# A change to a kernel

A Trainium2 kernel in raw Bass. Each change is traced through the code before it is run; then its result is given, and at the end why.

## The inputs

From the reference program:

~~~python
kernel_name = 'mk_flamingo_gated_d1_seqx_r4_59f3fa'
~~~

The reference program's inputs, by name, type and shape:

~~~text
x: float32 [4, 512, 512]
ctx_512: float32 [4, 512, 128]
g_xattn: float32 [1]
g_ffn: float32 [1]
L0_xattn_W_k: float32 [128, 128]
L0_xattn_b_k: float32 [128]
L0_xattn_ln_gamma: float32 [512]
L0_xattn_ln_beta: float32 [512]
L0_ffn_gate_w: float32 [512, 32]
L0_ffn_e_bias: float32 [32]
L0_ffn_Wu: float32 [32, 512, 256]
L0_ffn_Wd: float32 [32, 256, 512]
L0_ffn_Wsu: float32 [512, 1024]
L0_ffn_Wsd: float32 [1024, 512]
~~~

## The kernel

This version passes the check below. Parts that the changes do not touch are left out, as marked.

~~~python
from contextlib import ExitStack
import concourse.bass as bass
from concourse import mybir
P = 128
N_BATCH, SEQ, H = 4, 512, 512
DC = 128
TPB = SEQ // P
NT = N_BATCH * TPB
HB = H // P
E, INNER = 32, 256
IB = INNER // P
SI = 1024
SB = SI // P
TOPK, GROUPS, TOP_GROUPS, SCALE = 4, 4, 2, 2.5
EG = E // GROUPS
UNROLL = 4
N_TILES = -(-((NT * P * TOPK + E * (P - 1)) // P) // UNROLL) * UNROLL
W_SLOTS = 4
FAR = -1.0e30
def block_kernel(nc, x, ctx_in, g_xattn, g_ffn, w_k, b_k, ln_gamma, ln_beta,
                 gate_w, e_bias, w_up, w_down, w_sh_up, w_sh_down, out):
    f32, i32, u32 = mybir.dt.float32, mybir.dt.int32, mybir.dt.uint32
    f16, bf16 = mybir.dt.float16, mybir.dt.bfloat16
    ALU, ACT, AX = mybir.AluOpType, mybir.ActivationFunctionType, mybir.AxisListType
    ds = bass.ds
    with ExitStack() as stack:
        def sb(name, shape, dt=f32):
            return stack.enter_context(nc.sbuf_tensor(name, shape, dt))
        def bank(name):
            return stack.enter_context(nc.psum_tensor(name, [P, 512], f32))
        def sem(name):
            return stack.enter_context(nc.semaphore(name))
        h_dram = nc.dram_tensor("h_rows", (NT * P, H), f32).ap()
        y_dram = nc.dram_tensor("y_rows", (N_TILES * P, H), f32).ap()
        X = sb("X", [P, NT, H])
        X2 = X[:, :, :].rearrange("p t n -> p (t n)")
        HR = sb("HR", [P, TPB, H])
# ... lines 38 to 48 left out
        rel = sb("rel", [P, 2, SEQ])
        act = sb("act", [P, 2, SEQ])
        lgT = sb("lgT", [E, SEQ])
        LG = sb("LG", [P, NT, E])
# ... lines 53 to 61 left out
        mhalf = sb("mhalf", [P, TPB])
# ... lines 63 to 83 left out
        w4 = sb("w4", [P, NT * TOPK])
# ... lines 85 to 87 left out
        tend = sb("tend", [P, E])
# ... lines 89 to 91 left out
        s4i = sb("s4i", [P, NT * TOPK], u32)
        sp_i = sb("sp_i", [P, 2, NT * TOPK], u32)
        sp_f = sb("sp_f", [P, 2, NT * TOPK])
        eid = sb("eid", [P, 4])
        eid_i = sb("eid_i", [P, 2], i32)
        tab = sb("tab", [1, 2 * P], i32)
        done_tab = sb("done_tab", [1, E], i32)
        selA = sb("selA", [P, 2, TOPK, P], f16)
        selB = sb("selB", [P, 2, TOPK, N_TILES], f16)
        idx_g = sb("idx_g", [P, N_TILES], u32)
        idx_now = sb("idx_now", [P, UNROLL], u32)
        wu = sb("wu", [P, W_SLOTS, HB, INNER])
        wd = sb("wd", [P, W_SLOTS, IB, H])
        wu2 = wu[:, :, :, :].rearrange("p s h n -> p (s h n)")
        wd2 = wd[:, :, :, :].rearrange("p s h n -> p (s h n)")
        with ExitStack() as attention:
            def at(name, shape):
                return attention.enter_context(nc.sbuf_tensor(name, shape, f32))
            ctx_b = at("ctx_b", [P, TPB, DC])
            ctxT = at("ctxT", [DC, SEQ])
            kvT = at("kvT", [DC, SEQ])
            kv = at("kv", [P, TPB, DC])
            PS = at("PS", [P, TPB, SEQ])
            pT = at("pT", [P, TPB, SEQ])
            outT = at("outT", [DC, SEQ])
            t1 = at("t1", [P, 2, SEQ])
            t2 = at("t2", [P, 2, SEQ])
            ex = at("ex", [P, 2, SEQ])
            gam = at("gam", [P, SEQ])
            bet = at("bet", [P, SEQ])
        xg = sb("xg", [P, UNROLL, H])
        xgT = sb("xgT", [P, 2, HB, P])
        erel = sb("erel", [P, 2, INNER])
        eact = sb("eact", [P, 2, INNER])
        eactT = sb("eactT", [P, 2, IB, P])
        yb = sb("yb", [P, UNROLL, H])
        with ExitStack() as routing:
            tmp = routing.enter_context(nc.sbuf_tensor("tmp", [P, NT, TOPK, E], f32))
            oneh = routing.enter_context(nc.sbuf_tensor("oneh", [P, NT, TOPK, E], f32))
        yg = sb("yg", [P, 2, TOPK, H])
        yidx = sb("yidx", [P, 2, TOPK], u32)
        T = [bank("T0"), bank("T1")]
        U = [bank("U0"), bank("U1")]
        D = [bank("D0"), bank("D1"), bank("D2"), bank("D3")]
        names = """d_small d_x d_ctx d_w d_h d_out
            pool_c pool_r pool_idx pool_cidx
            dve_v dve_p dve_kv dve_pT dve_z dve_e dve_x1 dve_h dve_act dve_sh dve_hT dve_lg dve_ch
            dve_M dve_slot dve_tab dve_sel dve_cr dve_tabT dve_idx dve_eact dve_eT dve_y dve_out dve_cmb
            act_c act_ctxT act_kvT act_pT act_outT act_sim act_e act_r act_hT act_lgT act_sc act_xT act_er
            pe_wk pe_ctxT pe_kvT pe_kv pe_pT pe_outT pe_sim pe_up pe_down pe_hT pe_lgT pe_lg pe_rank
            pe_sel pe_tab pe_ix pe_xT pe_eu pe_eT pe_ed
            sp_w""".split()
        s = {n: sem(n) for n in names}
        d_wt = [sem(f"d_wt{i}") for i in range(W_SLOTS)]
        d_xg = [sem(f"d_xg{i}") for i in range(UNROLL)]
        d_y = [sem(f"d_y{i}") for i in range(UNROLL)]
        d_yg = [sem(f"d_yg{i}") for i in range(2)]
        def wait(eng, name, n):
            eng.wait_ge(s[name], n)
        def wait_first(eng, name, n):
            eng.wait_ge(s["pool_c"], 1)
            eng.wait_ge(s[name], n)
        gate_v = sb("gate_v", [P, 1])
        gate_p = sb("gate_p", [1, 1])
        def gate_pool(pool, name, n):
            wait(pool, name, n)
            pool.tensor_tensor(gate_p[:, :], mhalf[0:1, 0:1], mhalf[0:1, 0:1], ALU.add)
        blk = stack.enter_context(nc.Block())
        @blk.sync
        def _(sp):
# ... lines 162 to 188 left out
            def load(e, slot):
                sp.dma_start(wu[:, slot, :, :], wu_rows[:, ds(e * HB, HB), :]).then_inc(d_wt[slot], 16)
                sp.dma_start(wd[:, slot, :, :], wd_rows[:, ds(e * IB, IB), :]).then_inc(d_wt[slot], 16)
            for e in range(W_SLOTS):
                load(e, e)
            for e in range(W_SLOTS - 1):
                sp.wait_ge(d_wt[e], 32)
                sp.sem_inc(s["sp_w"], 1)
            wait(sp, "dve_tab", 2)
            with sp.Fori(W_SLOTS, E - W_SLOTS + 1, W_SLOTS) as i:
                for j in range(W_SLOTS):
                    free_at = sp.value_load(done_tab[0:1, ds(i + (j - W_SLOTS), 1)], min_val=1, max_val=N_TILES + 1)
# ... lines 201 to 204 left out
                    sp.sem_inc(s["sp_w"], 1)
            sp.wait_ge(d_wt[W_SLOTS - 1], 32 * (E // W_SLOTS))
            sp.sem_inc(s["sp_w"], 1)
            out_rows = out.rearrange("b (t p) n -> p (b t) n", p=P)
            with sp.Fori(0, NT) as t:
                wait(sp, "dve_out", t + 1)
                sp.dma_start(out_rows[:, ds(t, 1), :], X[:, ds(t, 1), :]).then_inc(s["d_out"], 16)
            wait(sp, "d_out", 16 * NT)
        @blk.gpsimd
        def _(pool):
            c = s["pool_c"]
            pool.memset(ident[:, :], 0.0).then_inc(c, 1)
            pool.memset(lower[:, :], 0.0).then_inc(c, 1)
            pool.memset(ones[:, :], 1.0).then_inc(c, 1)
            pool.memset(zeros[:, :], 0.0).then_inc(c, 1)
            pool.memset(mhalf[:, :], -0.5).then_inc(c, 1)
            pool.memset(lt44[:, :, :], 0.0).then_inc(c, 1)
            pool.memset(onesE[:, :], 1.0).then_inc(c, 1)
            pool.iota(iota_i[:, :], pattern=[[1, P]], base=0, channel_multiplier=0).then_inc(c, 1)
            pool.iota(part_i[:, :], pattern=[[0, 1]], base=0, channel_multiplier=1).then_inc(c, 1)
            pool.iota(tok_i[:, :], pattern=[[P, NT]], base=0, channel_multiplier=1).then_inc(c, 1)
            wait(pool, "pool_c", 10)
            pool.affine_select(out=ident[:, :], in_=ident[:, :], compare_op=ALU.not_equal, fill=1.0,
                               base=0, pattern=[[-1, P]], channel_multiplier=1).then_inc(c, 1)
            pool.affine_select(out=lower[:, :], in_=lower[:, :], compare_op=ALU.is_ge, fill=1.0,
                               base=0, pattern=[[-1, P]], channel_multiplier=1).then_inc(c, 1)
            pool.affine_select(out=lt44[:, :, :], in_=lt44[:, :, :], compare_op=ALU.is_ge, fill=1.0,
                               base=0, pattern=[[-1, GROUPS], [1, GROUPS]], channel_multiplier=0).then_inc(c, 1)
            pool.tensor_copy(iota_f[:, :], iota_i[:, :]).then_inc(c, 1)
            pool.tensor_copy(iota_h[:, :], iota_i[:, :]).then_inc(c, 1)
            pool.tensor_copy(part_f[:, :], part_i[:, :]).then_inc(c, 1)
            pool.tensor_copy(tok_f[:, :], tok_i[:, :]).then_inc(c, 1)
            pool.tensor_scalar(edge[:, :], iota_i[:, 0:NT], float(P), 0.0, ALU.mult, ALU.add).then_inc(c, 1)
            with pool.Fori(0, N_BATCH) as b:
                for j in range(3):
                    wait(pool, "dve_v", 3 * b + j + 1)
                    pool.tensor_tensor(rstd[:, j, :], veps[:, :], mhalf[:, :], ALU.pow).then_inc(s["pool_r"], 1)
            wait(pool, "dve_idx", 1)
            wait(pool, "d_h", 16 * N_BATCH)
            def gather(i, u, first):
                if not first:
                    wait_first(pool, "pe_xT", i + (u - UNROLL + 1))
                pool.tensor_copy(idx_now[:, u:u + 1], idx_g[:, ds(i + u, 1)]).then_inc(s["pool_idx"], 1)
                gate_pool(pool, "pool_idx", i + u + 1)
                pool.indirect_dma_start(out=xg[:, u, :], out_offset=None, in_=h_dram[:, :],
                                        in_offset=bass.IndirectOffsetOnAxis(ap=idx_now[:, u:u + 1], axis=0),
                                        bounds_check=NT * P - 1).then_inc(d_xg[u], 16)
            for u in range(UNROLL):
                gather(0, u, True)
            with pool.Fori(UNROLL, N_TILES - UNROLL + 1, UNROLL) as i:
                for u in range(UNROLL):
                    gather(i, u, False)
            for u in range(UNROLL):
                pool.wait_ge(d_y[u], 16 * (N_TILES // UNROLL))
            def combine(t, u, first):
                if not first:
                    wait_first(pool, "dve_cmb", TOPK * (t + (u - 1)))
                pool.tensor_copy(yidx[:, u, :], s4i[:, ds((t + u) * TOPK, TOPK)]).then_inc(s["pool_cidx"], 1)
                gate_pool(pool, "pool_cidx", t + u + 1)
                for k in range(TOPK):
                    pool.indirect_dma_start(out=yg[:, u, k, :], out_offset=None, in_=y_dram[:, :],
                                            in_offset=bass.IndirectOffsetOnAxis(ap=yidx[:, u, k:k + 1], axis=0),
                                            bounds_check=N_TILES * P - 1).then_inc(d_yg[u], 16)
            for u in range(2):
                combine(0, u, True)
            with pool.Fori(2, NT - 1, 2) as t:
                for u in range(2):
                    combine(t, u, False)
        @blk.scalar
        def _(ac):
            def go(out_, in_, func, name, **kw):
                return ac.activation(out_, in_, func, **kw).then_inc(s[name], 1)
            wait(ac, "d_small", 16 * 8)
            go(g_tanh[:, :], g_raw[:, :], ACT.Tanh, "act_c")
            wait(ac, "pe_wk", 1)
# ... lines 280 to 293 left out
            def relu(b, k):
                wait(ac, "pe_up", SB * b + k + 1)
                if k >= 2:
                    wait(ac, "dve_act", SB * b + k - 1)
                elif not (isinstance(b, int) and b == 0):
                    wait(ac, "dve_act", SB * b)
                go(rel[:, k % 2, :], U[k % 2][:, :], ACT.Relu, "act_r")
            def exps(b, it):
                wait(ac, "dve_z", TPB * b + it + 1)
                if it >= 2:
                    wait(ac, "dve_x1", TPB * b + it - 1)
                elif not (isinstance(b, int) and b == 0):
                    wait(ac, "dve_x1", TPB * b + it - 1)
                go(ex[:, it % 2, :], t2[:, it % 2, :], ACT.Exp, "act_e",
                   bias=nmax[:, it:it + 1], accum_out=esum[:, it:it + 1])
            def ends(b):
                slot = b % 2
                for it in (0, 2):
                    wait(ac, "pe_hT", TPB * b + it + 1)
                    dst = hT2[:, ds(slot * (HB * SEQ), HB * SEQ)].rearrange("p (h n) -> p h n", h=HB)
                    go(dst[:, :, it * P:(it + 1) * P], T[0][:, :].rearrange("p (h n) -> p h n", h=HB),
                       ACT.Copy, "act_hT")
                wait(ac, "pe_lgT", b + 1)
                go(lgT[:, :], U[0][0:E, :], ACT.Copy, "act_lgT")
# ... lines 318 to 321 left out
            with ac.Fori(1, N_BATCH) as b:
# ... lines 323 to 327 left out
                ends(b)
            wait(ac, "dve_lg", N_BATCH)
            go(sc[:, :, :], LG[:, :, :], ACT.Sigmoid, "act_sc")
            for k in range(SB):
                relu(N_BATCH - 1, k)
            def tile_in(i, u):
                wait(ac, "pe_xT", i + u + 1)
                go(xgT[:, u % 2, :, :], T[u % 2][:, :].rearrange("p (h n) -> p h n", h=HB), ACT.Copy, "act_xT")
            def tile_relu(i, u):
                wait(ac, "pe_eu", i + u + 1)
                go(erel[:, u % 2, :], U[u % 2][:, 0:INNER], ACT.Relu, "act_er")
            def store(i, u):
                wait(ac, "dve_y", i + u + 1)
                ac.dma_start(y_dram[ds((i + u) * P, P), :], yb[:, u, :]).then_inc(d_y[u], 16)
            tile_in(0, 0)
            tile_relu(0, 0)
            tile_in(0, 1)
            with ac.Fori(0, N_TILES - 2 * UNROLL + 1, UNROLL) as i:
                for u in range(UNROLL):
                    tile_in(i, u + 2)
                    tile_relu(i, u + 1)
                    store(i, u)
            for u in range(UNROLL):
                if u + 2 < UNROLL:
                    tile_in(N_TILES - UNROLL, u + 2)
                if u + 1 < UNROLL:
                    tile_relu(N_TILES - UNROLL, u + 1)
                store(N_TILES - UNROLL, u)
        @blk.vector
        def _(ve):
            chain = [0]
            def link(ins):
                chain[0] += 1
                ins.then_inc(s["dve_ch"], 1)
                wait(ve, "dve_ch", chain[0])
# ... lines 363 to 365 left out
            STEPS = 40
# ... lines 367 to 372 left out
                def settle(w=wait):
                    w(ve, "dve_e", STEPS * b + n[0])
# ... lines 375 to 437 left out
                ve.tensor_copy(LG2[:, ds(b * (TPB * E), TPB * E)], U[1][:, 0:TPB * E]).then_inc(s["dve_lg"], 1)
                wait(ve, "dve_h", TPB * b + TPB)
                assert n[0] == STEPS, n
            def square(b, k):
                wait(ve, "act_r", SB * b + k + 1)
                if k >= 2:
                    wait(ve, "pe_down", SB * b + k - 1)
                elif not (isinstance(b, int) and b == 0):
                    wait(ve, "pe_down", SB * b)
                ve.scalar_tensor_tensor(act[:, k % 2, :], U[k % 2][:, :], 0.0, rel[:, k % 2, :],
                                        ALU.max, ALU.mult).then_inc(s["dve_act"], 1)
            def add_shared(b):
                wait(ve, "pe_down", SB * b + SB)
                for it in range(TPB):
                    xs = X2[:, ds((TPB * b + it) * H, H)]
                    ve.scalar_tensor_tensor(xs, D[it][:, :], g_tanh[:, 1:2], xs, ALU.mult, ALU.add)\
                      .then_inc(s["dve_sh"], 1)
# ... lines 455 to 464 left out
            link(ve.tensor_reduce(m1, grp(sfc), AX.X, ALU.max))
            link(ve.tensor_tensor(grp(sm), grp(sfc), bc8(m1), ALU.is_equal))
            link(ve.tensor_reduce(cnt, grp(sm), AX.X, ALU.add))
            square(last, 0)
            link(ve.scalar_tensor_tensor(sm[:, :, :], sm[:, :, :], FAR, sfc[:, :, :], ALU.mult, ALU.add))
            link(ve.tensor_reduce(m2, grp(sm), AX.X, ALU.max))
            link(ve.tensor_scalar(q, cnt, 2.0, FAR, ALU.is_lt, ALU.mult))
# ... lines 472 to 476 left out
            own = g3.unsqueeze(3).broadcast_to([P, NT, GROUPS, GROUPS])
            link(ve.tensor_tensor(gcmp[:, 0, :, :, :], other, own, ALU.is_gt))
            link(ve.tensor_tensor(gcmp[:, 1, :, :, :], other, own, ALU.is_equal))
            square(last, 1)
            link(ve.tensor_tensor(gcmp[:, 1, :, :, :], gcmp[:, 1, :, :, :],
                                  lt44[:, :, :].unsqueeze(1).broadcast_to([P, NT, GROUPS, GROUPS]), ALU.mult))
            link(ve.tensor_tensor(gcmp[:, 0, :, :, :], gcmp[:, 0, :, :, :], gcmp[:, 1, :, :, :], ALU.add))
# ... lines 484 to 491 left out
                ve.max_index(idx8[:, t, :], top8[:, t, :], sm[:, t, :]).then_inc(s["dve_ch"], 1)
            chain[0] += NT
            wait(ve, "dve_ch", chain[0])
            square(last, 2)
            link(ve.tensor_copy(idxf[:, :, :], idx8[:, :, 0:TOPK]))
            o3 = oneh[:, :, :, :].rearrange("p t k e -> p (t k) e")
            t3 = tmp[:, :, :, :].rearrange("p t k e -> p (t k) e")
# ... lines 499 to 501 left out
            with nc.allow_low_precision("sums are 0 or 1"):
                ve.tensor_reduce(chosen[:, :, :], oneh[:, :, :, :].rearrange("p t k e -> p t e k"), AX.X, ALU.add)\
                  .then_inc(s["dve_M"], 1)
            square(last, 3)
            byk = lambda t: t.unsqueeze(2).broadcast_to([P, NT, TOPK, E])
            link(ve.tensor_tensor(tmp[:, :, :, :], oneh[:, :, :, :], byk(sc[:, :, :]), ALU.mult))
            link(ve.tensor_reduce(w4[:, :], t3, AX.X, ALU.add))
# ... lines 509 to 511 left out
            link(ve.reciprocal(wsum[:, :], wsum[:, :]))
            link(ve.tensor_tensor(w3, w3, wsum[:, :].unsqueeze(2).broadcast_to([P, NT, TOPK]), ALU.mult))
            link(ve.tensor_scalar(w4[:, :], w4[:, :], SCALE, g_tanh[:, 1:2], ALU.mult, ALU.mult))
            square(last, 4)
            wait(ve, "pe_rank", 1)
            for t in range(NT):
                link(ve.tensor_tensor(pre[:, t + 1, :], pre[:, t, :], T[1][:, t * E:(t + 1) * E], ALU.add))
            square(last, 5)
            c3 = tmp[:, 0:NT // TOPK, :, :].rearrange("p t k e -> p (t k e)").rearrange("p (e j) -> p e j", e=E)
            link(ve.tensor_tensor(c3, pre[:, NT, :].unsqueeze(2).broadcast_to([P, E, NT]),
                                  edge[:, :].unsqueeze(1).broadcast_to([P, E, NT]), ALU.is_gt))
            link(ve.tensor_reduce(n_tl[:, :], c3, AX.X, ALU.add))
            link(ve.tensor_tensor_scan(tend[:, :], onesE[:, :], n_tl[:, :], 0.0, ALU.mult, ALU.add))
            ve.tensor_scalar(done_tab[0:1, :], tend[0:1, :], 1.0, None, ALU.add).then_inc(s["dve_tab"], 1)
            link(ve.tensor_tensor(base[:, :], tend[:, :], n_tl[:, :], ALU.subtract))
            link(ve.tensor_scalar(base[:, :], base[:, :], float(P), None, ALU.mult))
            p16 = pre[:, 0:NT, :]
# ... lines 529 to 534 left out
            link(ve.tensor_scalar(eid_i[:, 1:2], eid_i[:, 0:1], W_SLOTS - 1, None, ALU.bitwise_and))
            link(ve.tensor_copy(eid[:, 1:2], eid_i[:, 1:2]))
            ve.tensor_scalar(eid[:, 0:1], eid[:, 0:1], 1.0, None, ALU.add).then_inc(s["dve_tabT"], 1)
            square(last, 6)
            link(ve.tensor_tensor(tmp[:, :, :, :], oneh[:, :, :, :], byk(p16), ALU.mult))
            link(ve.tensor_reduce(s4[:, :], t3, AX.X, ALU.add))
            link(ve.tensor_copy(s4i[:, :], s4[:, :]))
            link(ve.tensor_scalar(sp_i[:, 0, :], s4i[:, :], P - 1, None, ALU.bitwise_and))
            link(ve.tensor_scalar(sp_i[:, 1, :], s4i[:, :], 7, None, ALU.logical_shift_right))
            link(ve.tensor_copy(sp_f[:, :, :], sp_i[:, :, :]))
            square(last, 7)
            spf2 = sp_f[:, :, :].rearrange("p a n -> p (a n)")
            with ve.Fori(0, NT - 1, 2) as t:
                for u in range(2):
                    wait(ve, "pe_sel", t + u + 1)
                    for k in range(TOPK):
# ... lines 551 to 553 left out
                        ve.tensor_scalar(selB[:, u, k, :], iota_h[:, 0:N_TILES], spf2[:, ds(at + NT * TOPK, 1)],
                                         tok_f[:, ds(t + u, 1)], ALU.is_equal, ALU.mult)\
                          .then_inc(s["dve_sel"], 1)
            wait(ve, "pe_tab", 1)
            ve.tensor_copy(tab[0:1, :], U[1][0:1, 0:2 * P]).then_inc(s["dve_tab"], 1)
            wait(ve, "pe_ix", 1)
            ve.tensor_copy(idx_g[:, :], T[0][:, 0:N_TILES]).then_inc(s["dve_idx"], 1)
            add_shared(last)
            wait(ve, "dve_sh", 1 + NT)
            def tile_square(i, u):
                wait(ve, "act_er", i + u + 1)
                ve.scalar_tensor_tensor(eact[:, u % 2, :], U[u % 2][:, 0:INNER], 0.0, erel[:, u % 2, :],
                                        ALU.max, ALU.mult).then_inc(s["dve_eact"], 1)
            def tile_actT(i, u):
                wait(ve, "pe_eT", i + u + 1)
                ve.tensor_copy(eactT[:, u % 2, :, :],
                               D[u % 2][:, 0:INNER].rearrange("p (k n) -> p k n", k=IB)).then_inc(s["dve_eT"], 1)
            def tile_out(i, u, first):
                wait(ve, "pe_ed", i + u + 2)
                if not first:
                    ve.wait_ge(d_y[u], 4 * i)
                ve.tensor_copy(yb[:, u, :], D[2 + u % 2][:, :]).then_inc(s["dve_y"], 1)
            tile_square(0, 0)
            def tiles(i, first=False, final=False):
                for u in range(UNROLL):
                    tile_actT(i, u)
                    if not (final and u == UNROLL - 1):
                        tile_square(i, u + 1)
                    tile_out(i, u, first)
            tiles(0, first=True)
            with ve.Fori(UNROLL, N_TILES - 2 * UNROLL + 1, UNROLL) as i:
                tiles(i)
            tiles(N_TILES - UNROLL, final=True)
            with ve.Fori(0, NT - 1, 2) as t:
                for u in range(2):
                    ve.wait_ge(d_yg[u], 8 * TOPK * t + 16 * TOPK)
                    xs = X2[:, ds((t + u) * H, H)]
                    for k in range(TOPK):
                        w = w4[:, ds((t + u) * TOPK + k, 1)]
                        if k:
                            wait(ve, "dve_cmb", TOPK * (t + u) + k)
                        ve.scalar_tensor_tensor(xs, yg[:, u, k, :], w, xs, ALU.mult, ALU.add)\
                          .then_inc(s["dve_cmb"], 1)
                    wait(ve, "dve_cmb", TOPK * (t + u) + TOPK)
                    ve.sem_inc(s["dve_out"], 1)
        @blk.tensor
        def _(pe):
            def mm(o, l, r, start=True, stop=True):
                return pe.matmul(o, l, r, start=start, stop=stop)
            wait(pe, "d_small", 16 * 8)
            wait(pe, "pool_c", 18)
            pe.transpose(T[0][:, 0:DC], wk[:, :], ident[:, :]).then_inc(s["pe_wk"], 1)
# ... lines 606 to 664 left out
            def shared(b, ks):
                for k in ks:
                    if k == 0:
                        shared_up(b, 0)
                    if k + 1 < SB:
                        shared_up(b, k + 1)
                    shared_down(b, k)
            def ends(b):
                first = isinstance(b, int) and b == 0
                for it in range(TPB):
                    wait(pe, "dve_h", TPB * b + it + 1)
                    if it < 2:
                        wait(pe, ("act_pT", "dve_pT")[it], 2 * b + 2)
                    else:
                        wait(pe, ("act_hT", "dve_hT")[it - 2], 2 * b + 1)
                    for h in range(HB):
                        i_ = pe.transpose(T[it % 2][:, h * P:(h + 1) * P], HR[:, it, h * P:(h + 1) * P], ident[:, :])
                    i_.then_inc(s["pe_hT"], 1)
                wait(pe, "act_hT", 2 * b + 2)
                wait(pe, "dve_hT", 2 * b + 2)
                if not first:
                    wait(pe, "dve_act", SB * b)
                slot = b % 2
                for h in range(HB):
                    i_ = mm(U[0][0:E, :], gate[:, h, :], hT2[:, ds((slot * HB + h) * SEQ, SEQ)], h == 0, h == HB - 1)
                i_.then_inc(s["pe_lgT"], 1)
                wait_first(pe, "act_lgT", b + 1)
                for it in range(TPB):
                    i_ = pe.transpose(U[1][:, it * E:(it + 1) * E], lgT[:, it * P:(it + 1) * P], ident[0:E, 0:E])
                i_.then_inc(s["pe_lg"], 1)
            attend(0)
            ends(0)
            wait(pe, "d_w", 32)
            with pe.Fori(1, N_BATCH) as b:
                attend(b)
                wait(pe, "act_sim", TPB * b + TPB)
                shared(b - 1, range(SB))
                ends(b)
            last = N_BATCH - 1
            wait(pe, "dve_lg", N_BATCH)
            wait(pe, "dve_sh", 1 + TPB * last)
            shared(last, range(0, 4))
            wait(pe, "dve_M", 1)
            ch = chosen[:, :, :].rearrange("p t e -> p (t e)")
            mm(T[0][:, :], lower[:, :], ch)
            mm(T[1][:, :], ones[:, :], ch).then_inc(s["pe_rank"], 1)
            shared(last, range(4, SB))
            wait(pe, "dve_act", SB * N_BATCH)
            wait(pe, "dve_tabT", 1)
            for j in range(2):
                i_ = pe.transpose(U[1][0:1, j * P:(j + 1) * P], eid[:, j:j + 1], ident[:, :])
            i_.then_inc(s["pe_tab"], 1)
            pe.sem_inc(s["pe_sel"], 2)
            wait(pe, "dve_sel", 2 * TOPK)
            mm(T[0][:, 0:N_TILES], zeros[:, :], zeros[:, 0:N_TILES], True, False)
            with pe.Fori(0, NT - 1, 2) as t:
                for u in range(2):
                    wait(pe, "dve_sel", 2 * TOPK * (t + u + 1))
                    for k in range(TOPK):
                        i_ = mm(T[0][:, 0:N_TILES], selA[:, u, k, :], selB[:, u, k, :], False, False)
                    i_.then_inc(s["pe_sel"], 1)
            mm(T[0][:, 0:N_TILES], zeros[:, :], zeros[:, 0:N_TILES], False, True).then_inc(s["pe_ix"], 1)
            wait(pe, "dve_tab", 2)
            def rows(i, u, first):
                pe.wait_ge(d_xg[u % UNROLL], 4 * (i + (u - u % UNROLL)) + 16)
                if not first:
                    wait(pe, "act_xT", i + (u - 1))
                for h in range(HB):
                    i_ = pe.transpose(T[u % 2][:, h * P:(h + 1) * P], xg[:, u % UNROLL, h * P:(h + 1) * P], ident[:, :])
                i_.then_inc(s["pe_xT"], 1)
            slots = [pe.alloc_register(f"w_slot{j}") for j in range(2)]
            def up(i, u, first):
                ready = pe.value_load(tab[0:1, ds(i + u, 1)], min_val=1, max_val=E)
                slot = pe.value_load(tab[0:1, ds(i + (u + P), 1)], min_val=0, max_val=W_SLOTS - 1)
                wait(pe, "sp_w", ready)
                wait(pe, "act_xT", i + (u + 1))
                if not first:
                    wait(pe, "dve_eact", i + (u - 1))
                for h in range(HB):
                    i_ = mm(U[u % 2][:, 0:INNER], xgT[:, u % 2, h, :],
                            wu2[:, ds((slot * HB + h) * INNER, INNER)], h == 0, h == HB - 1)
                i_.then_inc(s["pe_eu"], 1)
                return slot
# ... lines 748 to 767 left out
            def tiles(i, first=False, final=False):
                for u in range(UNROLL):
                    act_t(i, u, first and u < 2)
                    if not (final and u + 2 >= UNROLL):
                        rows(i, u + 2, False)
                    if not (final and u + 1 >= UNROLL):
                        up(i, u + 1, first and u + 1 < 2)
                    down(i, u, first and u < 2)
            tiles(0, first=True)
            with pe.Fori(UNROLL, N_TILES - 2 * UNROLL + 1, UNROLL) as i:
                tiles(i)
            tiles(N_TILES - UNROLL, final=True)
_INS = ["x", "ctx_512", "g_xattn", "g_ffn", "L0_xattn_W_k", "L0_xattn_b_k", "L0_xattn_ln_gamma",
        "L0_xattn_ln_beta", "L0_ffn_gate_w", "L0_ffn_e_bias", "L0_ffn_Wu", "L0_ffn_Wd", "L0_ffn_Wsu",
        "L0_ffn_Wsd"]
def kernel(**inputs):
# ... lines 784 to 788 left out
    for name in _INS:
        a = np.ascontiguousarray(inputs[name])
        arrays[f"in_{name}"] = a
        args.append(nc.dram_tensor(f"in_{name}", a.shape, mybir.dt.from_np(a.dtype), kind="ExternalInput").ap())
    out = nc.dram_tensor("out", inputs["x"].shape, mybir.dt.float32, kind="ExternalOutput").ap()
# ... lines 794 to 797 left out
~~~

## The check

Each version is built for the chip and then run in the instruction-level simulator with its race detector on. The run must end, and the outputs must be finite and agree with the reference within bounds. A version can fail by a data race, a semaphore race, a deadlock, NaN or inf, wrong values, a read of memory that it has not written, or a refusal by the build. The simulator fills memory that was never written with NaN and refuses most reads of bytes that still belong to an earlier tile.

## Change 1, to the kernel above

~~~diff
--- before.py
+++ after.py
@@ -95,48 +95,49 @@
         eid = sb("eid", [P, 4])
         eid_i = sb("eid_i", [P, 2], i32)
         tab = sb("tab", [1, 2 * P], i32)
+        used_tab = sb("used_tab", [1, 2], i32)
         done_tab = sb("done_tab", [1, E], i32)
         selA = sb("selA", [P, 2, TOPK, P], f16)
         selB = sb("selB", [P, 2, TOPK, N_TILES], f16)
         idx_g = sb("idx_g", [P, N_TILES], u32)
         idx_now = sb("idx_now", [P, UNROLL], u32)
-        wu = sb("wu", [P, W_SLOTS, HB, INNER])
-        wd = sb("wd", [P, W_SLOTS, IB, H])
+        with ExitStack() as early:
+            def at(name, shape, where=early):
+                return where.enter_context(nc.sbuf_tensor(name, shape, f32))
+            wu = at("wu", [P, W_SLOTS, HB, INNER])
+            wd = at("wd", [P, W_SLOTS, IB, H])
+            with ExitStack() as attention:
+                ctx_b = at("ctx_b", [P, TPB, DC], attention)
+                ctxT = at("ctxT", [DC, SEQ], attention)
+                kvT = at("kvT", [DC, SEQ], attention)
+                kv = at("kv", [P, TPB, DC], attention)
+                PS = at("PS", [P, TPB, SEQ], attention)
+                pT = at("pT", [P, TPB, SEQ], attention)
+                outT = at("outT", [DC, SEQ], attention)
+                t1 = at("t1", [P, 2, SEQ], attention)
+                t2 = at("t2", [P, 2, SEQ], attention)
+                ex = at("ex", [P, 2, SEQ], attention)
+                gam = at("gam", [P, SEQ], attention)
+                bet = at("bet", [P, SEQ], attention)
+            xg = at("xg", [P, UNROLL, H])
+            xgT = at("xgT", [P, 2, HB, P])
+            erel = at("erel", [P, 2, INNER])
+            eact = at("eact", [P, 2, INNER])
+            eactT = at("eactT", [P, 2, IB, P])
+            yb = at("yb", [P, UNROLL, H])
+            tmp = at("tmp", [P, NT, TOPK, E])
+            oneh = at("oneh", [P, NT, TOPK, E])
         wu2 = wu[:, :, :, :].rearrange("p s h n -> p (s h n)")
         wd2 = wd[:, :, :, :].rearrange("p s h n -> p (s h n)")
-        with ExitStack() as attention:
-            def at(name, shape):
-                return attention.enter_context(nc.sbuf_tensor(name, shape, f32))
-            ctx_b = at("ctx_b", [P, TPB, DC])
-            ctxT = at("ctxT", [DC, SEQ])
-            kvT = at("kvT", [DC, SEQ])
-            kv = at("kv", [P, TPB, DC])
-            PS = at("PS", [P, TPB, SEQ])
-            pT = at("pT", [P, TPB, SEQ])
-            outT = at("outT", [DC, SEQ])
-            t1 = at("t1", [P, 2, SEQ])
-            t2 = at("t2", [P, 2, SEQ])
-            ex = at("ex", [P, 2, SEQ])
-            gam = at("gam", [P, SEQ])
-            bet = at("bet", [P, SEQ])
-        xg = sb("xg", [P, UNROLL, H])
-        xgT = sb("xgT", [P, 2, HB, P])
-        erel = sb("erel", [P, 2, INNER])
-        eact = sb("eact", [P, 2, INNER])
-        eactT = sb("eactT", [P, 2, IB, P])
-        yb = sb("yb", [P, UNROLL, H])
-        with ExitStack() as routing:
-            tmp = routing.enter_context(nc.sbuf_tensor("tmp", [P, NT, TOPK, E], f32))
-            oneh = routing.enter_context(nc.sbuf_tensor("oneh", [P, NT, TOPK, E], f32))
-        yg = sb("yg", [P, 2, TOPK, H])
-        yidx = sb("yidx", [P, 2, TOPK], u32)
+        yg = sb("yg", [P, UNROLL, TOPK, H])
+        yidx = sb("yidx", [P, UNROLL * TOPK], u32)
         T = [bank("T0"), bank("T1")]
         U = [bank("U0"), bank("U1")]
         D = [bank("D0"), bank("D1"), bank("D2"), bank("D3")]
         names = """d_small d_x d_ctx d_w d_h d_out
             pool_c pool_r pool_idx pool_cidx
             dve_v dve_p dve_kv dve_pT dve_z dve_e dve_x1 dve_h dve_act dve_sh dve_hT dve_lg dve_ch
-            dve_M dve_slot dve_tab dve_sel dve_cr dve_tabT dve_idx dve_eact dve_eT dve_y dve_out dve_cmb
+            dve_M dve_slot dve_tab dve_sel dve_cr dve_tabT dve_idx dve_eact dve_eT dve_y dve_out dve_cmb dve_done
             act_c act_ctxT act_kvT act_pT act_outT act_sim act_e act_r act_hT act_lgT act_sc act_xT act_er
             pe_wk pe_ctxT pe_kvT pe_kv pe_pT pe_outT pe_sim pe_up pe_down pe_hT pe_lgT pe_lg pe_rank
             pe_sel pe_tab pe_ix pe_xT pe_eu pe_eT pe_ed
@@ -145,12 +146,15 @@
         d_wt = [sem(f"d_wt{i}") for i in range(W_SLOTS)]
         d_xg = [sem(f"d_xg{i}") for i in range(UNROLL)]
         d_y = [sem(f"d_y{i}") for i in range(UNROLL)]
-        d_yg = [sem(f"d_yg{i}") for i in range(2)]
+        d_yg = [sem(f"d_yg{i}") for i in range(UNROLL)]
         def wait(eng, name, n):
             eng.wait_ge(s[name], n)
         def wait_first(eng, name, n):
             eng.wait_ge(s["pool_c"], 1)
             eng.wait_ge(s[name], n)
+        def load_used(eng):
+            wait(eng, "dve_tab", 3)
+            return eng.value_load(used_tab[0:1, 0:1], min_val=NT * TOPK, max_val=N_TILES)
         gate_v = sb("gate_v", [P, 1])
         gate_p = sb("gate_p", [1, 1])
         def gate_pool(pool, name, n):
@@ -194,7 +198,7 @@
             for e in range(W_SLOTS - 1):
                 sp.wait_ge(d_wt[e], 32)
                 sp.sem_inc(s["sp_w"], 1)
-            wait(sp, "dve_tab", 2)
+            wait(sp, "dve_tab", 3)
             with sp.Fori(W_SLOTS, E - W_SLOTS + 1, W_SLOTS) as i:
                 for j in range(W_SLOTS):
                     free_at = sp.value_load(done_tab[0:1, ds(i + (j - W_SLOTS), 1)], min_val=1, max_val=N_TILES + 1)
@@ -207,7 +211,7 @@
             sp.sem_inc(s["sp_w"], 1)
             out_rows = out.rearrange("b (t p) n -> p (b t) n", p=P)
             with sp.Fori(0, NT) as t:
-                wait(sp, "dve_out", t + 1)
+                wait(sp, "dve_cmb", TOPK * (t + 1))
                 sp.dma_start(out_rows[:, ds(t, 1), :], X[:, ds(t, 1), :]).then_inc(s["d_out"], 16)
             wait(sp, "d_out", 16 * NT)
         @blk.gpsimd
@@ -249,27 +253,31 @@
                 pool.indirect_dma_start(out=xg[:, u, :], out_offset=None, in_=h_dram[:, :],
                                         in_offset=bass.IndirectOffsetOnAxis(ap=idx_now[:, u:u + 1], axis=0),
                                         bounds_check=NT * P - 1).then_inc(d_xg[u], 16)
+            used = load_used(pool)
             for u in range(UNROLL):
                 gather(0, u, True)
             with pool.Fori(UNROLL, N_TILES - UNROLL + 1, UNROLL) as i:
+                with pool.If(i < used):
+                    for u in range(UNROLL):
+                        gather(i, u, False)
+            stored = pool.value_load(used_tab[0:1, 1:2], min_val=16, max_val=16 * N_TILES // UNROLL)
+            for u in range(UNROLL):
+                pool.wait_ge(d_y[u], stored)
+                pool.tensor_tensor(gate_p[:, :], mhalf[0:1, 0:1], mhalf[0:1, 0:1], ALU.add)
+            def combine(t, first):
+                pool.tensor_copy(yidx[:, :], s4i[:, ds(t * TOPK, UNROLL * TOPK)]).then_inc(s["pool_cidx"], UNROLL)
+                gate_pool(pool, "pool_cidx", t + UNROLL)
                 for u in range(UNROLL):
-                    gather(i, u, False)
-            for u in range(UNROLL):
-                pool.wait_ge(d_y[u], 16 * (N_TILES // UNROLL))
-            def combine(t, u, first):
-                if not first:
-                    wait_first(pool, "dve_cmb", TOPK * (t + (u - 1)))
-                pool.tensor_copy(yidx[:, u, :], s4i[:, ds((t + u) * TOPK, TOPK)]).then_inc(s["pool_cidx"], 1)
-                gate_pool(pool, "pool_cidx", t + u + 1)
-                for k in range(TOPK):
-                    pool.indirect_dma_start(out=yg[:, u, k, :], out_offset=None, in_=y_dram[:, :],
-                                            in_offset=bass.IndirectOffsetOnAxis(ap=yidx[:, u, k:k + 1], axis=0),
-                                            bounds_check=N_TILES * P - 1).then_inc(d_yg[u], 16)
-            for u in range(2):
-                combine(0, u, True)
-            with pool.Fori(2, NT - 1, 2) as t:
-                for u in range(2):
-                    combine(t, u, False)
+                    if not first:
+                        gate_pool(pool, "dve_cmb", TOPK * (t + (u + 1 - UNROLL)))
+                    for k in range(TOPK):
+                        at = u * TOPK + k
+                        pool.indirect_dma_start(out=yg[:, u, k, :], out_offset=None, in_=y_dram[:, :],
+                                                in_offset=bass.IndirectOffsetOnAxis(ap=yidx[:, at:at + 1], axis=0),
+                                                bounds_check=N_TILES * P - 1).then_inc(d_yg[u], 16)
+            combine(0, True)
+            with pool.Fori(UNROLL, NT - UNROLL + 1, UNROLL) as t:
+                combine(t, False)
         @blk.scalar
         def _(ac):
             def go(out_, in_, func, name, **kw):
@@ -298,6 +306,11 @@
                 elif not (isinstance(b, int) and b == 0):
                     wait(ac, "dve_act", SB * b)
                 go(rel[:, k % 2, :], U[k % 2][:, :], ACT.Relu, "act_r")
+            def relu_last(k, odd=0):
+                b = N_BATCH - 1
+                wait(ac, "pe_up", k + (SB * b + 1))
+                wait(ac, "dve_act", k + (SB * b - 1))
+                go(rel[:, odd, :], U[odd][:, :], ACT.Relu, "act_r")
             def exps(b, it):
                 wait(ac, "dve_z", TPB * b + it + 1)
                 if it >= 2:
@@ -328,8 +341,6 @@
                 ends(b)
             wait(ac, "dve_lg", N_BATCH)
             go(sc[:, :, :], LG[:, :, :], ACT.Sigmoid, "act_sc")
-            for k in range(SB):
-                relu(N_BATCH - 1, k)
             def tile_in(i, u):
                 wait(ac, "pe_xT", i + u + 1)
                 go(xgT[:, u % 2, :, :], T[u % 2][:, :].rearrange("p (h n) -> p h n", h=HB), ACT.Copy, "act_xT")
@@ -339,20 +350,31 @@
             def store(i, u):
                 wait(ac, "dve_y", i + u + 1)
                 ac.dma_start(y_dram[ds((i + u) * P, P), :], yb[:, u, :]).then_inc(d_y[u], 16)
+            used = load_used(ac)
             tile_in(0, 0)
             tile_relu(0, 0)
             tile_in(0, 1)
+            def tiles(i, final=False):
+                for u in range(UNROLL):
+                    if u + 2 < UNROLL:
+                        tile_in(i, u + 2)
+                    elif not final:
+                        with ac.If(i + UNROLL < used):
+                            tile_in(i, u + 2)
+                    if u + 1 < UNROLL:
+                        tile_relu(i, u + 1)
+                    elif not final:
+                        with ac.If(i + UNROLL < used):
+                            tile_relu(i, u + 1)
+                    store(i, u)
             with ac.Fori(0, N_TILES - 2 * UNROLL + 1, UNROLL) as i:
-                for u in range(UNROLL):
-                    tile_in(i, u + 2)
-                    tile_relu(i, u + 1)
-                    store(i, u)
-            for u in range(UNROLL):
-                if u + 2 < UNROLL:
-                    tile_in(N_TILES - UNROLL, u + 2)
-                if u + 1 < UNROLL:
-                    tile_relu(N_TILES - UNROLL, u + 1)
-                store(N_TILES - UNROLL, u)
+                with ac.If(i < used):
+                    tiles(i)
+            with ac.If(used > N_TILES - UNROLL):
+                tiles(N_TILES - UNROLL, final=True)
+            with ac.Fori(0, SB - 1, 2) as k:
+                relu_last(k)
+                relu_last(k + 1, 1)
         @blk.vector
         def _(ve):
             chain = [0]
@@ -465,7 +487,6 @@
             link(ve.tensor_reduce(m1, grp(sfc), AX.X, ALU.max))
             link(ve.tensor_tensor(grp(sm), grp(sfc), bc8(m1), ALU.is_equal))
             link(ve.tensor_reduce(cnt, grp(sm), AX.X, ALU.add))
-            square(last, 0)
             link(ve.scalar_tensor_tensor(sm[:, :, :], sm[:, :, :], FAR, sfc[:, :, :], ALU.mult, ALU.add))
             link(ve.tensor_reduce(m2, grp(sm), AX.X, ALU.max))
             link(ve.tensor_scalar(q, cnt, 2.0, FAR, ALU.is_lt, ALU.mult))
@@ -477,7 +498,6 @@
             own = g3.unsqueeze(3).broadcast_to([P, NT, GROUPS, GROUPS])
             link(ve.tensor_tensor(gcmp[:, 0, :, :, :], other, own, ALU.is_gt))
             link(ve.tensor_tensor(gcmp[:, 1, :, :, :], other, own, ALU.is_equal))
-            square(last, 1)
             link(ve.tensor_tensor(gcmp[:, 1, :, :, :], gcmp[:, 1, :, :, :],
                                   lt44[:, :, :].unsqueeze(1).broadcast_to([P, NT, GROUPS, GROUPS]), ALU.mult))
             link(ve.tensor_tensor(gcmp[:, 0, :, :, :], gcmp[:, 0, :, :, :], gcmp[:, 1, :, :, :], ALU.add))
@@ -492,7 +512,6 @@
                 ve.max_index(idx8[:, t, :], top8[:, t, :], sm[:, t, :]).then_inc(s["dve_ch"], 1)
             chain[0] += NT
             wait(ve, "dve_ch", chain[0])
-            square(last, 2)
             link(ve.tensor_copy(idxf[:, :, :], idx8[:, :, 0:TOPK]))
             o3 = oneh[:, :, :, :].rearrange("p t k e -> p (t k) e")
             t3 = tmp[:, :, :, :].rearrange("p t k e -> p (t k) e")
@@ -502,7 +521,6 @@
             with nc.allow_low_precision("sums are 0 or 1"):
                 ve.tensor_reduce(chosen[:, :, :], oneh[:, :, :, :].rearrange("p t k e -> p t e k"), AX.X, ALU.add)\
                   .then_inc(s["dve_M"], 1)
-            square(last, 3)
             byk = lambda t: t.unsqueeze(2).broadcast_to([P, NT, TOPK, E])
             link(ve.tensor_tensor(tmp[:, :, :, :], oneh[:, :, :, :], byk(sc[:, :, :]), ALU.mult))
             link(ve.tensor_reduce(w4[:, :], t3, AX.X, ALU.add))
@@ -512,16 +530,19 @@
             link(ve.reciprocal(wsum[:, :], wsum[:, :]))
             link(ve.tensor_tensor(w3, w3, wsum[:, :].unsqueeze(2).broadcast_to([P, NT, TOPK]), ALU.mult))
             link(ve.tensor_scalar(w4[:, :], w4[:, :], SCALE, g_tanh[:, 1:2], ALU.mult, ALU.mult))
-            square(last, 4)
             wait(ve, "pe_rank", 1)
             for t in range(NT):
                 link(ve.tensor_tensor(pre[:, t + 1, :], pre[:, t, :], T[1][:, t * E:(t + 1) * E], ALU.add))
-            square(last, 5)
             c3 = tmp[:, 0:NT // TOPK, :, :].rearrange("p t k e -> p (t k e)").rearrange("p (e j) -> p e j", e=E)
             link(ve.tensor_tensor(c3, pre[:, NT, :].unsqueeze(2).broadcast_to([P, E, NT]),
                                   edge[:, :].unsqueeze(1).broadcast_to([P, E, NT]), ALU.is_gt))
             link(ve.tensor_reduce(n_tl[:, :], c3, AX.X, ALU.add))
             link(ve.tensor_tensor_scan(tend[:, :], onesE[:, :], n_tl[:, :], 0.0, ALU.mult, ALU.add))
+            ve.tensor_copy(used_tab[0:1, 0:1], tend[0:1, E - 1:E]).then_inc(s["dve_tab"], 1)
+            link(ve.tensor_scalar(eid[0:1, 2:3], tend[0:1, E - 1:E], float(UNROLL - 1), None, ALU.add))
+            link(ve.tensor_copy(eid_i[0:1, 0:1], eid[0:1, 2:3]))
+            link(ve.tensor_scalar(used_tab[0:1, 1:2], eid_i[0:1, 0:1], 2, 4, ALU.logical_shift_right,
+                                  ALU.logical_shift_left))
             ve.tensor_scalar(done_tab[0:1, :], tend[0:1, :], 1.0, None, ALU.add).then_inc(s["dve_tab"], 1)
             link(ve.tensor_tensor(base[:, :], tend[:, :], n_tl[:, :], ALU.subtract))
             link(ve.tensor_scalar(base[:, :], base[:, :], float(P), None, ALU.mult))
@@ -535,14 +556,12 @@
             link(ve.tensor_scalar(eid_i[:, 1:2], eid_i[:, 0:1], W_SLOTS - 1, None, ALU.bitwise_and))
             link(ve.tensor_copy(eid[:, 1:2], eid_i[:, 1:2]))
             ve.tensor_scalar(eid[:, 0:1], eid[:, 0:1], 1.0, None, ALU.add).then_inc(s["dve_tabT"], 1)
-            square(last, 6)
             link(ve.tensor_tensor(tmp[:, :, :, :], oneh[:, :, :, :], byk(p16), ALU.mult))
             link(ve.tensor_reduce(s4[:, :], t3, AX.X, ALU.add))
             link(ve.tensor_copy(s4i[:, :], s4[:, :]))
             link(ve.tensor_scalar(sp_i[:, 0, :], s4i[:, :], P - 1, None, ALU.bitwise_and))
             link(ve.tensor_scalar(sp_i[:, 1, :], s4i[:, :], 7, None, ALU.logical_shift_right))
             link(ve.tensor_copy(sp_f[:, :, :], sp_i[:, :, :]))
-            square(last, 7)
             spf2 = sp_f[:, :, :].rearrange("p a n -> p (a n)")
             with ve.Fori(0, NT - 1, 2) as t:
                 for u in range(2):
@@ -558,8 +577,6 @@
             ve.tensor_copy(tab[0:1, :], U[1][0:1, 0:2 * P]).then_inc(s["dve_tab"], 1)
             wait(ve, "pe_ix", 1)
             ve.tensor_copy(idx_g[:, :], T[0][:, 0:N_TILES]).then_inc(s["dve_idx"], 1)
-            add_shared(last)
-            wait(ve, "dve_sh", 1 + NT)
             def tile_square(i, u):
                 wait(ve, "act_er", i + u + 1)
                 ve.scalar_tensor_tensor(eact[:, u % 2, :], U[u % 2][:, 0:INNER], 0.0, erel[:, u % 2, :],
@@ -573,29 +590,53 @@
                 if not first:
                     ve.wait_ge(d_y[u], 4 * i)
                 ve.tensor_copy(yb[:, u, :], D[2 + u % 2][:, :]).then_inc(s["dve_y"], 1)
+            used = load_used(ve)
             tile_square(0, 0)
             def tiles(i, first=False, final=False):
                 for u in range(UNROLL):
                     tile_actT(i, u)
-                    if not (final and u == UNROLL - 1):
+                    if u + 1 < UNROLL:
                         tile_square(i, u + 1)
+                    elif not final:
+                        with ve.If(i + UNROLL < used):
+                            tile_square(i, u + 1)
                     tile_out(i, u, first)
             tiles(0, first=True)
             with ve.Fori(UNROLL, N_TILES - 2 * UNROLL + 1, UNROLL) as i:
-                tiles(i)
-            tiles(N_TILES - UNROLL, final=True)
-            with ve.Fori(0, NT - 1, 2) as t:
-                for u in range(2):
-                    ve.wait_ge(d_yg[u], 8 * TOPK * t + 16 * TOPK)
-                    xs = X2[:, ds((t + u) * H, H)]
-                    for k in range(TOPK):
-                        w = w4[:, ds((t + u) * TOPK + k, 1)]
-                        if k:
-                            wait(ve, "dve_cmb", TOPK * (t + u) + k)
-                        ve.scalar_tensor_tensor(xs, yg[:, u, k, :], w, xs, ALU.mult, ALU.add)\
-                          .then_inc(s["dve_cmb"], 1)
-                    wait(ve, "dve_cmb", TOPK * (t + u) + TOPK)
-                    ve.sem_inc(s["dve_out"], 1)
+                with ve.If(i < used):
+                    tiles(i)
+            with ve.If(used > N_TILES - UNROLL):
+                tiles(N_TILES - UNROLL, final=True)
+            ve.memset(gate_v[:, :], 0.0).then_inc(s["dve_done"], 1)
+            def combine(t, u):
+                ve.wait_ge(d_yg[u], 4 * TOPK * t + 16 * TOPK)
+                xs = X2[:, ds((t + u) * H, H)]
+                for k in range(TOPK):
+                    w = w4[:, ds((t + u) * TOPK + k, 1)]
+                    if k:
+                        wait(ve, "dve_cmb", TOPK * (t + u) + k)
+                    ve.scalar_tensor_tensor(xs, yg[:, u, k, :], w, xs, ALU.mult, ALU.add)\
+                      .then_inc(s["dve_cmb"], 1)
+            def square_last(k, odd):
+                b = N_BATCH - 1
+                wait(ve, "act_r", k + (SB * b + 1))
+                wait(ve, "pe_down", k + (SB * b - 1))
+                ve.scalar_tensor_tensor(act[:, odd, :], U[odd][:, :], 0.0, rel[:, odd, :],
+                                        ALU.max, ALU.mult).then_inc(s["dve_act"], 1)
+            square_last(0, 0)
+            square_last(1, 1)
+            with ve.Fori(0, NT - 2 * UNROLL + 1, UNROLL) as t:
+                for u in range(UNROLL):
+                    combine(t, u)
+                    if u % 2:
+                        continue
+                    square_at = [t // 2 + 2, t // 2 + 3][u // 2]
+                    square_last(square_at, u // 2)
+            wait(ve, "dve_cmb", TOPK * (NT - UNROLL))
+            add_shared(last)
+            wait(ve, "dve_sh", 1 + NT)
+            for u in range(UNROLL):
+                combine(NT - UNROLL, u)
         @blk.tensor
         def _(pe):
             def mm(o, l, r, start=True, stop=True):
@@ -700,16 +741,11 @@
                 wait(pe, "act_sim", TPB * b + TPB)
                 shared(b - 1, range(SB))
                 ends(b)
-            last = N_BATCH - 1
-            wait(pe, "dve_lg", N_BATCH)
-            wait(pe, "dve_sh", 1 + TPB * last)
-            shared(last, range(0, 4))
             wait(pe, "dve_M", 1)
             ch = chosen[:, :, :].rearrange("p t e -> p (t e)")
             mm(T[0][:, :], lower[:, :], ch)
             mm(T[1][:, :], ones[:, :], ch).then_inc(s["pe_rank"], 1)
-            shared(last, range(4, SB))
-            wait(pe, "dve_act", SB * N_BATCH)
+            wait(pe, "dve_lg", N_BATCH)
             wait(pe, "dve_tabT", 1)
             for j in range(2):
                 i_ = pe.transpose(U[1][0:1, j * P:(j + 1) * P], eid[:, j:j + 1], ident[:, :])
@@ -724,7 +760,8 @@
                         i_ = mm(T[0][:, 0:N_TILES], selA[:, u, k, :], selB[:, u, k, :], False, False)
                     i_.then_inc(s["pe_sel"], 1)
             mm(T[0][:, 0:N_TILES], zeros[:, :], zeros[:, 0:N_TILES], False, True).then_inc(s["pe_ix"], 1)
-            wait(pe, "dve_tab", 2)
+            used = load_used(pe)
+            wait(pe, "dve_sh", 1 + TPB * (N_BATCH - 1))
             def rows(i, u, first):
                 pe.wait_ge(d_xg[u % UNROLL], 4 * (i + (u - u % UNROLL)) + 16)
                 if not first:
@@ -768,15 +805,25 @@
             def tiles(i, first=False, final=False):
                 for u in range(UNROLL):
                     act_t(i, u, first and u < 2)
-                    if not (final and u + 2 >= UNROLL):
+                    if u + 2 < UNROLL:
                         rows(i, u + 2, False)
-                    if not (final and u + 1 >= UNROLL):
+                    elif not final:
+                        with pe.If(i + UNROLL < used):
+                            rows(i, u + 2, False)
+                    if u + 1 < UNROLL:
                         up(i, u + 1, first and u + 1 < 2)
+                    elif not final:
+                        with pe.If(i + UNROLL < used):
+                            up(i, u + 1, False)
                     down(i, u, first and u < 2)
             tiles(0, first=True)
             with pe.Fori(UNROLL, N_TILES - 2 * UNROLL + 1, UNROLL) as i:
-                tiles(i)
-            tiles(N_TILES - UNROLL, final=True)
+                with pe.If(i < used):
+                    tiles(i)
+            with pe.If(used > N_TILES - UNROLL):
+                tiles(N_TILES - UNROLL, final=True)
+            wait(pe, "dve_done", 1)
+            shared(N_BATCH - 1, range(SB))
 _INS = ["x", "ctx_512", "g_xattn", "g_ffn", "L0_xattn_W_k", "L0_xattn_b_k", "L0_xattn_ln_gamma",
         "L0_xattn_ln_beta", "L0_ffn_gate_w", "L0_ffn_e_bias", "L0_ffn_Wu", "L0_ffn_Wd", "L0_ffn_Wsu",
         "L0_ffn_Wsd"]
~~~

### Trace

1. Hunks in order.
- Memory: adds `used_tab`. `wu`, `wd`, the attention tensors, `xg` to `yb`, `tmp` and `oneh` now sit in one scope, `early`, which closes before `yg`, `yidx`, `gate_v` and `gate_p` are taken. `yg` grows to 4 slots and `yidx` to 16 words.
- Semaphores: adds `dve_done` and two `d_yg`, which makes four; `load_used` waits for `dve_tab` 3.
- SP: the weight loop waits for `dve_tab` 3; the output loop waits for `dve_cmb`.
- Pool: gathers under `If(i < used)`, waits on `d_y` for `stored`, and combines four rows at a time.
- ACT: `relu` of the last batch moves to the end; tile groups become conditional.
- DVE: the last batch's squares and `add_shared(last)` move after the expert tiles; `used_tab` is computed; tile groups become conditional; `combine` is interleaved with `square_last`.
- PE: `shared(last)` moves behind `dve_done`; tile groups become conditional.

2. `used_tab`. `tend` is finished by a `link` before `ve.tensor_copy(used_tab[0:1, 0:1], ...)`. The second word is ((used+3)>>2)<<4. For used = 80 it is 83>>2 = 20, times 16 = 320, which is 20 groups of 16. `eid[0:1, 2:3]` and `eid_i[0:1, 0:1]` are each written and linked before they are read. The increments of `dve_tab` are the used copy, `done_tab` and `tab`, so 3 comes with the last of them, after the link on the second word. This closes.

3. Group counts. N_TILES is ceil(12256/128) = 96. Pool issues group i only for i < used. PE, ACT and DVE prefetch across a group boundary only under `i + UNROLL < used`, and the last group runs under `used > 92`. With used = 80, the groups are 0 to 76 on all engines. Group 76 sees 80 < 80 as false and prefetches nothing. Each `d_y[u]` ends at 16·20 = 320 = `stored`. The counts agree.

4. The last batch's shared part. `relu_last(k)` waits for `pe_up` 25+k and `dve_act` 23+k. `square_last(k)` waits for `act_r` 25+k and `pe_down` 23+k. For k = 2 this is `dve_act` 25 (square 0 done) and `pe_down` 25 (down 0 done), the same numbers as the old `SB * b + k - 1`. In the DVE loop t = 0, 4, 8 gives squares 2,3, then 4,5, then 6,7, eight in all with the first two. The new order removed `wait(pe, "dve_act", SB * N_BATCH)` before the transpose into `U[1]`. `wait(pe, "dve_lg", N_BATCH)` now covers the last DVE read of `U[1]`, since the late squares have not begun. The internals of `shared_up` and `shared_down` are not printed.

5. Does `combine` deadlock with the squares? Pool's combine for t = 4 waits at u for `dve_cmb` 4·(t+u-3), so for u = 0 it waits for 4, the end of row 0. DVE's wait for row 4 is `d_yg[0]` at 16·4 + 64 = 128, met by 8 DMAs. PE reaches `shared` after `dve_done`, which DVE posts before any combine. No cycle shows in the printed lines.

6. SP's output. Row t needs `dve_cmb` 4(t+1). Rows 12 to 15 receive `add_shared(last)` before `combine(12, u)`, with `dve_sh` 17 waited for. The X rows are therefore final when stored.

7. Addresses of the overlays. Take offset 0 at the start of `wu`. `wu` is 4·4·256·4 = 16384 bytes and `wd` is 4·2·512·4 = 16384, so the attention scope begins at 32768. When it closes, `xg` also begins at 32768 and holds 4·512·4 = 8192 bytes; slot 0 is 32768 to 34815. After `early` closes the space from 0 is free again. `yg` takes 4·4·512·4 = 32768 bytes, exactly `wu` plus `wd`. `yidx` follows at 32768 with 64 bytes, on columns 0 to 15 of `xg[:, 0, :]`.

8. Is `yg` over `wu` and `wd` ordered? Pool waits for all `d_y` stores. A store follows `dve_y`, which follows PE's down matmul. The weights of experts used in tiles were waited for through `sp_w`. An expert at the end of the list without tokens could still be loading, and Pool has no wait on `d_wt`, so this is possible only for such inputs. `yidx` is first written after the same `d_y` waits, when the gathers and the reads of `xg` are over.

9. What of `gate_v` and `gate_p`? They are taken by `sb(...)` after `yidx`, still after `early` closed. `gate_v` starts at 32832, and `gate_p` at 32836 if packed or 32864 with padding to 32 bytes. Both fall inside `xg[:, 0, :]`, about column 17 or column 24, on partition 0 for `gate_p`. In the old layout `yg` filled 16384 bytes, exactly `tmp` plus `oneh`, so `yidx` and both gates came after all the shared space. The change removed that.

10. Is `gate_p` written while `xg` is live? `gather` runs `gate_pool(pool, "pool_idx", ...)`, whose body is `pool.tensor_tensor(gate_p[:, :], ...)`, and then starts the indirect DMA into `xg[:, u, :]`. First trip: u = 0 writes `gate_p` with no increment and issues the DMA into `xg[0]`; u = 1 then writes `gate_p` again, waiting only for `pool_idx` 2, while the DMA on `d_xg[0]` is in flight. Nothing on Pool waits for `d_xg[0]`. Both write the same four bytes of partition 0. The gates of u = 2 and 3 do the same, and none is ordered with PE's transposes reading `xg[:, 0, ...]`.

11. Could the allocator avoid the overlap? A layout without reuse would add `xg` to `yb` (26624), `tmp` and `oneh` (16384) and `yg` on top of the attention tensors (43008), `X`, the weights and the rest. The scopes exist for reuse, and a freed hole filled from its start gives the same addresses. The Trainium skill does not say how this allocator places tensors. It does say that a DMA's data has landed only at its full completion count, so issue order on Pool does not protect the gather.

12. Consequences. The overlap is met in the first expert gathers on every schedule. A -1.0 (mhalf + mhalf) landing after the row would also spoil one value of token data, but the unordered pair comes first. The empty-expert load against `yg` ranks well below it. The forecast is a data race between the write of `gate_p` and the gather into `xg[:, 0, :]`.

Verdict before the run: it fails with a data race (chance of passing: 6 in 100).

### Result

The version failed with a data race.

~~~text
RaceCondition: Single-core race (core 0)
WRITE(gate_v) without proper synchronization with prior op READ(ctx_b) which is PE instruction #2, but this WRITE is only synchronized with PE instructions through #0.
Prior Instruction I-2005 :  PE Matmult wait:S[d_ctx]>=16 out=[dt.float32@T0_set:[[512, 128], [1, 128]]] in=[dt.float32@ident_set:[[128, 128], [1, 128]], dt.float32@ctx_b_set:[[512, 128], [1, 128]]] start_tensor_calc=True stop_tensor_calc=True is_transpose=True tile_size=(128, 128) tile_position=(0, 0) 
Current Instruction I-917 : DVE Memset wait:S[dve_e]>=4 out=[dt.float32@gate_v_set:[[1, 128], [1, 1]]] mode=Const constant=0 
~~~

## Trying a fix

Step 9 found this placement: `gate_v` at 32832 lies inside reused space. `ctx_b` starts at 32768, so DVE's memset meets PE's transpose of `ctx_b`. Both gates are live throughout, so both must be allocated before `early` opens; extra waits could not protect that sharing.

~~~diff
--- before.py
+++ after.py
@@ -102,4 +102,6 @@
         idx_g = sb("idx_g", [P, N_TILES], u32)
         idx_now = sb("idx_now", [P, UNROLL], u32)
+        gate_v = sb("gate_v", [P, 1])
+        gate_p = sb("gate_p", [1, 1])
         with ExitStack() as early:
             def at(name, shape, where=early):
@@ -156,6 +158,4 @@
             wait(eng, "dve_tab", 3)
             return eng.value_load(used_tab[0:1, 0:1], min_val=NT * TOPK, max_val=N_TILES)
-        gate_v = sb("gate_v", [P, 1])
-        gate_p = sb("gate_p", [1, 1])
         def gate_pool(pool, name, n):
             wait(pool, name, n)
~~~

With both gates below `wu`, no scoped tensor can share their bytes. `yidx` still overlays `ctx_b` and `xg`, but its first write follows the `d_y` waits. Two risks remain hidden: `yidx` is rewritten for the next four rows without a wait for the earlier index reads, and a late weight load could meet `yg`. Neither looks as certain as the cured overlap, so a pass is likelier than not. Chance of passing: 72 in 100.

The patched version failed with a data race.

~~~text
RaceCondition: Single-core race (core 0)
WRITE(gate_p) without proper synchronization with prior op WRITE(gate_p) which is Pool instruction #286, but this WRITE is only synchronized with Pool instructions through #285.
Prior Instruction I-442 :  PL TensorTensor wait:S[pool_idx]>=R[Pool_tmp_439] out=[dt.float32@gate_p_set:[[1, 1], [1, 1]]] in=[dt.float32@mhalf_set:[[4, 1], [1, 1]], dt.float32@mhalf_set:[[4, 1], [1, 1]]] op=AluOpType.add 
Current Instruction I-460 :  PL TensorTensor wait:S[d_y0]>=R[Pool_tmp_load_used_tab_450] out=[dt.float32@gate_p_set:[[1, 1], [1, 1]]] in=[dt.float32@mhalf_set:[[4, 1], [1, 1]], dt.float32@mhalf_set:[[4, 1], [1, 1]]] op=AluOpType.add 
~~~

### A second try, on top of the first

The first fault is gone; another that it hid shows. I-442 is the last `pool_idx` gate of `gather`, I-460 the new gate behind `d_y0`. Both write `gate_p`. At the `d_y0` wait Pool is synchronized with itself only through #285, while the gate is #286: a gate increments nothing, and here a later Pool increment that is waited for, like the next copy's, would cover it. `gather` always has that copy between gates. The added `d_y` gates and the added `dve_cmb` gates in `combine` lack it, so they would clash in turn. A repair must separate these writes; own columns need no semaphore, since each reuse follows a `pool_cidx` wait. `combine` also rewrites `yidx` with nothing showing that the previous 16 gathers have read it; a wait for `dve_cmb` at `TOPK * t` restores the dropped protection.

~~~diff
--- before.py
+++ after.py
@@ -103,5 +103,5 @@
         idx_now = sb("idx_now", [P, UNROLL], u32)
         gate_v = sb("gate_v", [P, 1])
-        gate_p = sb("gate_p", [1, 1])
+        gate_p = sb("gate_p", [1, 1 + UNROLL])
         with ExitStack() as early:
             def at(name, shape, where=early):
@@ -158,7 +158,7 @@
             wait(eng, "dve_tab", 3)
             return eng.value_load(used_tab[0:1, 0:1], min_val=NT * TOPK, max_val=N_TILES)
-        def gate_pool(pool, name, n):
+        def gate_pool(pool, name, n, col=0):
             wait(pool, name, n)
-            pool.tensor_tensor(gate_p[:, :], mhalf[0:1, 0:1], mhalf[0:1, 0:1], ALU.add)
+            pool.tensor_tensor(gate_p[:, col:col + 1], mhalf[0:1, 0:1], mhalf[0:1, 0:1], ALU.add)
         blk = stack.enter_context(nc.Block())
         @blk.sync
@@ -264,11 +264,13 @@
             for u in range(UNROLL):
                 pool.wait_ge(d_y[u], stored)
-                pool.tensor_tensor(gate_p[:, :], mhalf[0:1, 0:1], mhalf[0:1, 0:1], ALU.add)
+                pool.tensor_tensor(gate_p[:, u + 1:u + 2], mhalf[0:1, 0:1], mhalf[0:1, 0:1], ALU.add)
             def combine(t, first):
+                if not first:
+                    wait_first(pool, "dve_cmb", TOPK * t)
                 pool.tensor_copy(yidx[:, :], s4i[:, ds(t * TOPK, UNROLL * TOPK)]).then_inc(s["pool_cidx"], UNROLL)
                 gate_pool(pool, "pool_cidx", t + UNROLL)
                 for u in range(UNROLL):
                     if not first:
-                        gate_pool(pool, "dve_cmb", TOPK * (t + (u + 1 - UNROLL)))
+                        gate_pool(pool, "dve_cmb", TOPK * (t + (u + 1 - UNROLL)), u + 1)
                     for k in range(TOPK):
                         at = u * TOPK + k
~~~

Column 0 stays with the copy gates; columns 1 to 4 are written once per round, and the `pool_cidx` wait covers the earlier writes. The wait before the `yidx` copy cannot deadlock: DVE finishes rows below t from gathers already issued, with squares that PE and ACT feed on their own. It narrows the overlap between rounds but keeps groups of four. Left over are the late weight load against `yg` and the hidden internals of `shared`, so a pass is likelier but not safe. Chance of passing: 66 in 100.

The patched version passed the check.

The run confirms the moved gates and their own columns together; it was not run on a chip. The overlap of `gate_v` with `ctx_b` is cured. The own columns only quiet the check on `gate_p`: the gates store the same unread value as before and order nothing new. The second try's "must separate these writes" is too strict, since an increment on the gate and a wait that counts it would order them too. The first try also goes too far: printed code only writes the gates, so waits that kept each write out of the time in which the overlaid data is live could have protected the sharing; moving the gates is the simpler cure. No run tested the `yidx` wait alone. Waiting for `TOPK * t` adds more order than needed: each group's gathers now follow every row of the previous group, giving up that overlap and making the per-slot `dve_cmb` waits redundant. A tokenless last expert's weights could still be loading under `yg`; Pool should wait for them.

## Why change 1 failed

The deciding rule for the first fault is the code's scoped allocation: a tensor taken after a scope closes may receive its bytes, and use in an earlier phase then needs ordering against the scope's tensors. Before the change, `yg` ended 43008 bytes after the start of `ctx_b`, the end of the overlaid region, so both gates lay behind it.

The second fault has its own rule, shown by the race detector: a second write to the same bytes must be ordered after the first, on one engine too (PE's matmuls apart). A wait covers only work followed by an increment that it can reach. The older kernel had `gate_pool` only after a copy that increments `pool_idx` or `pool_cidx`, and its `d_y` and `dve_cmb` waits wrote no gate.

By the Trainium skill's overview, engines run independently and unsynchronised access to the same memory is a real hazard. A memset of `gate_v` landing after the load of `ctx_b` and before its transpose would replace context values with 0.0. The clash within `gate_p` is milder: both writes store the same sum, which nothing printed reads.

The trace in hindsight. Steps 7 and 9 decided it: the gates fall into reused space. The trace then followed `gate_p` against `xg` and never tested `gate_v` against `ctx_b`, the reported pair.

Step 12 is false: "met in the first expert gathers". The conflict reported is in the attention phase, at `dve_e` 4. The result settles step 11's doubt about placement.

The trace did not test gates against each other. It listed neither the `d_y` gates nor the gates inside `combine` as successive writes without an increment between them.

Step 5 missed that `combine` rewrote all of `yidx` before any `dve_cmb` gate, while earlier gathers might still read it. The patched version waits before the copy. Step 8's possible weight load under `yg` stays open there: Pool still has no wait tied to it. Step 4 left the unseen `shared_up` and `shared_down` open.

To carry over. When tensors move into a closed scope, recompute the address of every small tensor taken afterwards and compare it with each overlaid tensor in every phase, including scratch words written from the kernel's first phase. When a scratch write is added, find the increment that orders it after the previous write of the same bytes, or give it bytes of its own.
